# A change to a kernel

A Trainium2 kernel in Tile. Each change is traced through the code before it is run; then its result is given, and at the end why.

## The inputs

The reference program's inputs, by name, type and shape:

~~~text
L0_attn_x: float32 [16, 1024, 256]
L0_attn_ln_gamma: float32 [256]
L0_attn_ln_beta: float32 [256]
L0_attn_Wq: float32 [256, 256]
L0_attn_bq: float32 [256]
L0_attn_Wk: float32 [256, 256]
L0_attn_bk: float32 [256]
L0_attn_Wv: float32 [256, 256]
L0_attn_bv: float32 [256]
L0_attn_Wo: float32 [256, 256]
L0_attn_bo: float32 [256]
L0_ffn_combine_weights: float32 [2048, 8]
L0_ffn_top_idx: int32 [512, 8]
L0_ffn_W1: float32 [8, 256, 1024]
L0_ffn_b1: float32 [8, 1024]
L0_ffn_W2: float32 [8, 1024, 256]
L0_ffn_b2: float32 [8, 256]
L0_c: float32 [16, 256]
L0_wmod: float32 [256, 1536]
~~~

## The kernel

This version passes the check below. Parts that the changes do not touch are left out, as marked.

~~~python
from contextlib import ExitStack
import numpy as np
import concourse.bass as bass
import concourse.tile as tile
from concourse import mybir
from concourse.bass import ts
from concourse.masks import make_identity
from concourse._compat import with_exitstack
F32 = mybir.dt.float32
BF16 = mybir.dt.bfloat16
F32R = mybir.dt.float32r
I32 = mybir.dt.int32
# ... lines 13 to 15 left out
P = 128
EPS = 1e-5
# ... lines 18 to 20 left out
@with_exitstack
def adaln_block_kernel(
    ctx: ExitStack,
    tc: tile.TileContext,
    x: bass.AP,
    ln_gamma: bass.AP,
    ln_beta: bass.AP,
    Wq: bass.AP,
    bq: bass.AP,
    Wk: bass.AP,
    bk: bass.AP,
    Wv: bass.AP,
    bv: bass.AP,
    Wo: bass.AP,
    bo: bass.AP,
    combine: bass.AP,
    top_idx: bass.AP,
    W1: bass.AP,
    b1: bass.AP,
    W2: bass.AP,
    b2: bass.AP,
    cT: bass.AP,
    wmod: bass.AP,
    rope_cos: bass.AP,
    rope_sin: bass.AP,
    out: bass.AP,
):
    nc = tc.nc
    B, L, D = x.shape
    H = 16
    DH = D // H
    KC = D // P
    NT = L // P
    GH = 4
    NG = H // GH
    W = 32
    QC = 512
    NC = L // QC
    TC = QC // P
    scale = 1.0 / float(np.sqrt(DH))
    const = ctx.enter_context(tc.tile_pool(name="const", bufs=1))
    dram = ctx.enter_context(tc.tile_pool(name="dram", bufs=1, space=bass.MemoryType.DRAM))
    ident = const.tile([P, P], F32, name="ident")
    make_identity(nc, ident)
    eps = const.tile([P, NT], F32, name="eps")
    nc.vector.memset(eps, EPS)
    mhalf = const.tile([P, NT], F32, name="mhalf")
    nc.vector.memset(mhalf, -0.5)
    mod_a = dram.tile([B, 3 * D], F32, name="mod_a")
    mod_b = dram.tile([B, 3 * D], F32, name="mod_b")
    with tc.tile_pool(name="mod", bufs=1) as mp, tc.tile_pool(
        name="mod_ps", bufs=2, space=bass.MemoryType.PSUM
    ) as mps:
        c_sb = mp.tile([P, KC, B], F32, name="c_sb")
        nc.sync.dma_start(out=c_sb, in_=cT.rearrange("(k p) b -> p k b", p=P))
        wm = mp.tile([P, KC, 6 * D], F32, name="wm")
        nc.sync.dma_start(out=wm, in_=wmod.rearrange("(k p) n -> p k n", p=P))
        sg = mp.tile([P, KC, B], F32, name="sg")
        nc.scalar.activation(sg, c_sb, AF.Sigmoid)
        nc.vector.tensor_mul(sg, sg, c_sb)
        mod = mp.tile([B, 6 * D], F32, name="mod")
        for n in range(6 * D // 512):
            ps = mps.tile([B, 512], F32, name="ps")
            for k in range(KC):
                nc.tensor.matmul(
                    ps, lhsT=sg[:, k, :], rhs=wm[:, k, ts(n, 512)], start=(k == 0), stop=(k == KC - 1)
                )
            nc.scalar.copy(mod[:, ts(n, 512)], ps)
        for half, dst in ((0, mod_a), (1, mod_b)):
            o = half * 3 * D
            m3 = mod[:, o : o + 3 * D]
            sc, g = m3[:, D : 2 * D], m3[:, 2 * D : 3 * D]
            nc.vector.tensor_scalar_add(sc, sc, 1.0)
            sign = mp.tile([B, D], F32, name="sign")
            nc.vector.tensor_scalar(sign, g, 0.0, 2.0, ALU.is_ge, ALU.mult)
            nc.vector.tensor_scalar_add(sign, sign, -1.0)
            mag = mp.tile([B, D], F32, name="mag")
            nc.vector.tensor_mul(mag, g, sign)
            nc.vector.tensor_scalar_max(mag, mag, 0.25)
            nc.vector.tensor_mul(g, mag, sign)
# ... lines 101 to 106 stand in the diff
        ps_1 = actx.enter_context(tc.tile_pool(name="ps_1", bufs=1, space=bass.MemoryType.PSUM))
        wqk = wts.tile([P, KC, 2, 2, P], F32, name="wqk")
        bcol = wts.tile([P, 2, 2], F32, name="bcol")
        wv_sb = wts.tile([P, KC, D], F32, name="wv_sb")
        wo_sb = wts.tile([P, KC, D], F32, name="wo_sb")
        for dst, src in ((wv_sb, Wv), (wo_sb, Wo)):
            nc.sync.dma_start(out=dst, in_=src.rearrange("(k p) n -> p k n", p=P))
        bo_bc = wts.tile([P, D], F32, name="bo_bc")
        nc.sync.dma_start(out=bo_bc, in_=bo.partition_broadcast(P))
        bvc = wts.tile([P, KC], F32, name="bvc")
        nc.sync.dma_start(out=bvc, in_=bv.rearrange("(k p) -> p k", p=P))
        gam = wts.tile([P, KC], F32, name="gam")
        nc.sync.dma_start(out=gam, in_=ln_gamma)
        bet = wts.tile([P, KC], F32, name="bet")
        nc.sync.dma_start(out=bet, in_=ln_beta)
        cosT = wts.tile([P, L], F32, name="cosT")
        sinT = wts.tile([P, L], F32, name="sinT")
        with tc.tile_pool(name="tab", bufs=1) as tb:
            for n, (wsrc, bsrc) in enumerate(((Wq, bq), (Wk, bk))):
                raw = tb.tile([P, KC, D], F32, name=f"raw{n}", tag=f"raw{n}")
                nc.sync.dma_start(out=raw, in_=wsrc.rearrange("(k p) n -> p k n", p=P))
                for e in range(2):
                    nc.vector.tensor_copy(wqk[:, :, n, e, :], raw[:, :, e::2])
                nc.sync.dma_start(out=bcol[:, n, :], in_=bsrc.rearrange("(p e) -> p e", e=2))
            for dst, src, nm, o in ((cosT, rope_cos, "cos", 0), (sinT, rope_sin, "sin", 1)):
                tab = tb.tile([P, NT, DH], F32, name=f"tab_{nm}", tag=f"tab_{nm}")
                nc.sync.dma_start(out=tab, in_=src)
                for c in range(NC):
                    wide = tb.tile([P, TC, P], F32, name=f"wide_{nm}_{c}", tag="wide")
                    nc.vector.tensor_copy(
                        wide.rearrange("p t (h d) -> p t h d", d=HD),
                        tab[:, ts(c, TC), None, o::2].to_broadcast([P, TC, H, HD]),
                    )
                    pt = ps_1.tile([P, TC, P], F32, name=f"ptab_{nm}_{c}", tag="misc")
                    for i in range(TC):
                        nc.tensor.transpose(pt[:, i, :], wide[:, i, :], ident)
                    nc.scalar.copy(dst[:, ts(c, QC)], pt.rearrange("p t q -> p (t q)"))
        pbo = ps_1.tile([P, D], F32, name="pbo", tag="misc")
        for k in range(KC):
            nc.tensor.matmul(
                pbo,
                lhsT=bvc[:, k : k + 1].to_broadcast([P, P]),
                rhs=wo_sb[:, k, :],
                start=(k == 0),
                stop=(k == KC - 1),
            )
        nc.vector.tensor_tensor(bo_bc, pbo, bo_bc, ALU.add)
        two = actx.enter_context(tc.tile_pool(name="two", bufs=2))
        wk = actx.enter_context(tc.tile_pool(name="wk", bufs=2))
        identb = wts.tile([P, P], BF16, name="identb")
        nc.vector.tensor_copy(identb, ident)
        cmask = wts.tile([P, P], BF16, name="cmask")
        nc.gpsimd.memset(cmask, 0.0)
        nc.gpsimd.affine_select(
            out=cmask, in_=cmask, compare_op=ALU.is_ge, fill=NEG, base=0, pattern=[[-1, P]], channel_multiplier=1
        )
        v_tiles = []
        for n in range(2):
            t = wts.tile([P, NT, H * VW + W - VW], F32, name=f"v_pad{n}", tag=f"v_pad{n}")
            nc.gpsimd.memset(t, 0.0)
            nc.vector.memset(
# ... lines 168 to 174 stand in the diff
        ops_d = [dram.tile([2, H, W, L], F32, name=f"ops{n}", tag=f"ops{n}") for n in range(2)]
        with tc.tile_pool(name="cst", bufs=1) as cp:
            zeros = cp.tile([P, L], F32, name="zeros")
            nc.vector.memset(zeros, 0.0)
            ones = cp.tile([H, L], F32, name="ones")
            nc.vector.memset(ones, 1.0)
            for d in ops_d:
                for n in range(2):
                    for r in range(DH, W):
                        one = n == 1 and r == DH
                        nc.sync.dma_start(out=d[n, :, r, :], in_=ones if one else zeros[0:H, :])
        max_d = [dram.tile([NC, GH, QC], F32, name=f"max{n}", tag=f"max{n}") for n in range(2)]
# ... lines 187 to 237 stand in the diff
                s["xnT", half] = wk.tile([P, KC, QC], F32, name=f"xnT_{b}_{half}", tag="xnT")
            pt = ps_1.tile([P, TC, P], F32, name=f"ptx_{b}_{half}_{k}", tag="misc")
            for i in range(TC):
                nc.tensor.transpose(pt[:, i, :], s["h", half][:, i, ts(k, P)], ident)
            nc.scalar.activation(
                s["xnT", half][:, k, :],
                pt.rearrange("p t q -> p (t q)"),
                AF.Identity,
# ... lines 246 to 259 stand in the diff
                    t, ps, bcol[:, n, e : e + 1], tab[:, ts(half, QC)], ALU.add, ALU.mult
                )
                s["rot", e, f] = t
            if e == 0:
                return
            first, second = s["rot", 0, 0], s["rot", 0, 1]
            nc.gpsimd.tensor_tensor(first, first, s["rot", 1, 1], ALU.subtract)
# ... lines 267 to 393 stand in the diff
                w = (c + 1) * QC - q0
                last = (c + 1) * TC - 1
                if j == 0:
                    acc[c] = ps_1.tile([P, QC], F32, name=f"o_{b}_{G}_{c}", tag="acc")
                for g in range(GH):
                    h = G * GH + g
                    nc.tensor.matmul(
                        acc[c][W * g : W * (g + 1), QC - w : QC],
                        lhsT=v[:, j, h * VW : h * VW + W],
                        rhs=ps[c, j][:, g, 0:w],
                        start=(j == 0),
                        stop=(j == last),
# ... lines 406 to 412 stand in the diff
                    pt = ps_1.tile([P, TC, P], F32, name=f"po_{b}_{G}_{c}", tag="misc")
                    for k in range(TC):
                        nc.tensor.transpose(pt[:, k, :], oT[:, ts(k, P)], ident)
# ... lines 416 to 430 stand in the diff
            s = S[b]
            oTs = {}
            def turn(c, k):
                if k == 0:
                    oTs[c] = wk.tile([P, KC, QC], F32, name=f"onT_{b}_{c}", tag="onT", bufs=1)
                pt = ps_1.tile([P, TC, P], F32, name=f"pn_{b}_{c}_{k}", tag="misc")
# ... lines 437 to 540 stand in the diff
    NF = FF // P
    NCT = C // P
    N = combine.shape[0]
    shift = L.bit_length() - 1
    assert L == 1 << shift
    idx_pool = ctx.enter_context(tc.tile_pool(name="idx_pool", bufs=1))
    fw = ctx.enter_context(tc.tile_pool(name="fw", bufs=2))
    fk = ctx.enter_context(tc.tile_pool(name="fk", bufs=2))
    fps = ctx.enter_context(tc.tile_pool(name="fps", bufs=2, space=bass.MemoryType.PSUM))
    idx = idx_pool.tile([P, NCT, E], I32, name="idx")
    nc.sync.dma_start(out=idx, in_=top_idx.rearrange("(t p) e -> p t e", p=P))
    bidx = idx_pool.tile([P, NCT, E], I32, name="bidx")
    nc.vector.tensor_single_scalar(bidx, idx, shift, ALU.arith_shift_right)
    widx = idx_pool.tile([P, NCT, E], I32, name="widx")
    nc.vector.tensor_scalar_min(widx, idx, float(N - 1))
    idxf = idx_pool.tile([P, NCT, E], F32, name="idxf")
    nc.vector.tensor_copy(idxf, idx)
    b1_sb = idx_pool.tile([P, E, NF], F32, name="b1_sb")
    nc.sync.dma_start(out=b1_sb, in_=b1)
    def gather(dst, table, index):
        nc.gpsimd.indirect_dma_start(
            out=dst,
            out_offset=None,
            in_=table,
            in_offset=bass.IndirectOffsetOnAxis(ap=index, axis=0),
        )
    xg = idx_pool.tile([P, E, NCT, D], F32, name="xg")
    for e in range(E):
        for t in range(NCT):
            gather(xg[:, e, t, :], out[:, :], idx[:, t, e : e + 1])
    for e in range(E):
        w1_sb = fw.tile([P, KC, FF], F32, name=f"w1_{e}", tag="w1")
        nc.sync.dma_start(out=w1_sb, in_=W1[e].rearrange("(k p) f -> p k f", p=P))
        w2_sb = fw.tile([P, NF, D], F32, name=f"w2_{e}", tag="w2")
        nc.sync.dma_start(out=w2_sb, in_=W2[e].rearrange("(k p) d -> p k d", p=P))
        b2_bc = fw.tile([P, D], F32, name=f"b2_{e}", tag="b2")
        nc.sync.dma_start(out=b2_bc, in_=b2[e].partition_broadcast(P))
        modg = fw.tile([P, NCT, 3 * D], F32, name=f"modg_{e}", tag="modg")
        cw = fw.tile([P, NCT, E], F32, name=f"cw_{e}", tag="cw")
        for t in range(NCT):
            gather(modg[:, t, :], mod_b[:, :], bidx[:, t, e : e + 1])
            gather(cw[:, t, :], combine[:, :], widx[:, t, e : e + 1])
        xe = xg[:, e, :, :]
        mv = fk.tile([P, NCT, 2], F32, name=f"fmv_{e}", tag="fmv")
        for t in range(NCT):
            st = fk.tile([P, 6], F32, name=f"fst_{e}_{t}", tag="fst")
            nc.vector.bn_stats(st, xe[:, t, :])
            nc.vector.bn_aggr(mv[:, t, :], st)
        rstd = fk.tile([P, NCT], F32, name=f"frstd_{e}", tag="frstd")
        nc.gpsimd.tensor_tensor(rstd, mv[:, :, 1], eps[:, :NCT], ALU.add)
        nc.gpsimd.tensor_tensor(rstd, rstd, mhalf[:, :NCT], ALU.pow)
        hn = fk.tile([P, NCT, D], F32, name=f"hn_{e}", tag="hn")
        for t in range(NCT):
            nc.vector.tensor_scalar(
                hn[:, t, :], xe[:, t, :], mv[:, t, 0:1], rstd[:, t : t + 1], ALU.subtract, ALU.mult
            )
        nc.vector.tensor_tensor(hn, hn, modg[:, :, D : 2 * D], ALU.mult)
        nc.vector.tensor_tensor(hn, hn, modg[:, :, 0:D], ALU.add)
        hT = fk.tile([P, KC, C], F32, name=f"hT_{e}", tag="hT")
        for k in range(KC):
            pt = fps.tile([P, NCT, P], F32, name=f"fpt_{e}_{k}", tag="fpt")
            for t in range(NCT):
                nc.tensor.transpose(pt[:, t, :], hn[:, t, ts(k, P)], ident)
            nc.vector.tensor_copy(hT[:, k, :], pt.rearrange("p t q -> p (t q)"))
        gT = fk.tile([P, NF, C], F32, name=f"gT_{e}", tag="gT")
        for f in range(NF):
            ph = fps.tile([P, C], F32, name=f"ph_{e}_{f}", tag="ph")
            for k in range(KC):
                nc.tensor.matmul(
                    ph, lhsT=w1_sb[:, k, ts(f, P)], rhs=hT[:, k, :], start=(k == 0), stop=(k == KC - 1)
                )
            nc.scalar.activation(
                gT[:, f, :], ph, AF.Gelu_apprx_tanh, bias=b1_sb[:, e, f : f + 1]
            )
        for t in range(NCT):
            po = fps.tile([P, D], F32, name=f"fo_{e}_{t}", tag="fo")
            for f in range(NF):
                nc.tensor.matmul(
                    po, lhsT=gT[:, f, ts(t, P)], rhs=w2_sb[:, f, :], start=(f == 0), stop=(f == NF - 1)
                )
            y = fk.tile([P, D], F32, name=f"fy_{e}_{t}", tag="fy")
            nc.vector.tensor_tensor(y, po, b2_bc, ALU.add)
            nc.vector.scalar_tensor_tensor(
                y, y, cw[:, t, e : e + 1], modg[:, t, 2 * D : 3 * D], ALU.mult, ALU.mult
            )
            pi = fps.tile([P, P], F32, name=f"pi_{e}_{t}", tag="fpt")
            nc.tensor.transpose(pi, idxf[:, t, e : e + 1].to_broadcast([P, P]), ident)
            same = fk.tile([P, P], F32, name=f"same_{e}_{t}", tag="same")
            nc.vector.tensor_scalar(same, pi, idxf[:, t, e : e + 1], None, ALU.is_equal)
            psum = fps.tile([P, D], F32, name=f"fs_{e}_{t}", tag="fs")
            nc.tensor.matmul(psum, lhsT=same, rhs=y, start=True, stop=True)
            cur = fk.tile([P, D], F32, name=f"cur_{e}_{t}", tag="cur")
            gather(cur, out[:, :], idx[:, t, e : e + 1])
            nc.vector.tensor_tensor(cur, psum, cur, ALU.add)
# ... lines 635 to 640 left out
def rope_tables(L, d):
# ... lines 642 to 644 left out
    a = (np.arange(L, dtype=np.float32)[:, None] * inv[None, :]).astype(np.float64)
    cos = np.repeat(np.cos(a), 2, axis=1)
    sin = np.stack([-np.sin(a), np.sin(a)], axis=-1).reshape(L, d)
    def tiled(t):
        return np.ascontiguousarray(t.astype(np.float32).reshape(L // P, P, d).transpose(1, 0, 2))
    return tiled(cos), tiled(sin)
def laid_out(inputs):
    a = {k: np.asarray(v) for k, v in inputs.items()}
    _, L, D = a["L0_attn_x"].shape
    E, FF = a["L0_ffn_b1"].shape
    cos, sin = rope_tables(L, 16)
# ... lines 656 to 677 left out
def build(arrays):
    import concourse.bacc as bacc
    nc = bacc.Bacc("TRN2", target_bir_lowering=False, num_devices=1)
    args = [
        nc.dram_tensor(n, v.shape, mybir.dt.from_np(v.dtype), kind="ExternalInput").ap()
        for n, v in arrays.items()
    ]
    B, L, D = arrays["in_x_dram"].shape
    args.append(nc.dram_tensor("out_0_dram", (B * L, D), F32, kind="ExternalOutput").ap())
# ... lines 687 to 694 left out
~~~

## The check

Each version is built for the chip and then run in the instruction-level simulator with its race detector on. The run must end, and the outputs must be finite and agree with the reference within bounds. A version can fail by a data race, a semaphore race, a deadlock, NaN or inf, wrong values, a read of memory that it has not written, or a refusal by the build. The simulator fills memory that was never written with NaN and refuses most reads of bytes that still belong to an earlier tile. Tile gives a tile its slot at its first write; tiles of one tag take their slots in the order in which the code first writes them, while other ready work may be reordered; a deadlock over slots is found when the kernel is built.

## Change 1, to the kernel above

~~~diff
--- before.py
+++ after.py
@@ -101,6 +101,14 @@
             nc.sync.dma_start(out=dst[:, :], in_=m3)
     VW = DH + 1
     HD = DH // 2
+    blocks = [(c, j) for c in range(NC) for j in range((c + 1) * TC)]
+    NS = len(blocks)
+    mid = TC
+    MAX_BLOCKS = (
+        [(i, 0) for i in range(TC - 1, -1, -1)]
+        + [(i, 0) for i in range(TC, NT)]
+        + [(i, 1) for i in range(NT - 1, TC - 1, -1)]
+    )
     with ExitStack() as actx:
         wts = actx.enter_context(tc.tile_pool(name="wts", bufs=1))
         ps_s = actx.enter_context(tc.tile_pool(name="ps_s", bufs=3, space=bass.MemoryType.PSUM))
@@ -168,7 +176,7 @@
                 t[:, :, 0 : H * VW].rearrange("p t (h c) -> p t h c", c=VW)[:, :, :, DH : DH + 1], 1.0
             )
             v_tiles.append(t)
-        RING = 4
+        RING = 3
         q_ring, k_ring = (
             [wts.tile([P, L], F32, name=f"{nm}o{n}", tag=f"{nm}o{n}") for n in range(RING)] for nm in "qk"
         )
@@ -187,51 +195,66 @@
         S = [dict() for _ in range(B)]
         def load(b):
             s = S[b]
-            s["x"] = two.tile([P, NT, D], F32, name=f"x_{b}", tag="x", bufs=3)
+            s["x"] = two.tile([P, NT, D], F32, name=f"x_{b}", tag="x", bufs=4)
             nc.sync.dma_start(out=s["x"], in_=x[b].rearrange("(t p) d -> p t d", p=P))
-            s["mod"] = two.tile([P, 3, D], F32, name=f"mod_{b}", tag="mod", bufs=3)
+            s["mod"] = two.tile([P, 3, D], F32, name=f"mod_{b}", tag="mod", bufs=4)
             nc.sync.dma_start(
                 out=s["mod"].rearrange("p a d -> p (a d)"),
                 in_=mod_a[b, :].partition_broadcast(P),
             )
-        def stats(src, name):
-            st = wk.tile([P, TC, 6], F32, name=f"st_{name}", tag=f"st_{name}")
-            mv = wk.tile([P, TC, 2], F32, name=f"mv_{name}", tag=f"mv_{name}")
-            for i in range(TC):
-                nc.vector.bn_stats(st[:, i, :], src[:, i, :])
-                nc.vector.bn_aggr(mv[:, i, :], st[:, i, :])
-            r = wk.tile([P, TC], F32, name=f"rstd_{name}", tag=f"rstd_{name}")
-            nc.gpsimd.tensor_tensor(r, mv[:, :, 1], eps[:, :TC], ALU.add)
-            nc.gpsimd.tensor_tensor(r, r, mhalf[:, :TC], ALU.pow)
-            return mv, r
-        def norm(dst, src, mv, rstd):
-            for i in range(TC):
-                nc.vector.tensor_scalar(
-                    dst[:, i, :], src[:, i, :], mv[:, i, 0:1], rstd[:, i : i + 1], ALU.subtract, ALU.mult
-                )
         def steps_h(b, half):
             s = S[b]
-            bc = [P, TC, D]
             mine = {}
-            def one():
-                mine["x"] = stats(s["x"][:, ts(half, TC), :], "x")
-            def two_():
-                h = wk.tile([P, TC, D], F32, name=f"h_{b}_{half}", tag="h")
-                s["h", half] = h
-                norm(h, s["x"][:, ts(half, TC), :], *mine["x"])
-                nc.gpsimd.tensor_tensor(h, h, s["mod"][:, 1:2, :].to_broadcast(bc), ALU.mult)
-                nc.gpsimd.tensor_tensor(h, h, s["mod"][:, 0:1, :].to_broadcast(bc), ALU.add)
-            def three():
+            def stat(of, i):
+                if i == 0:
+                    mine["st"] = wk.tile([P, TC, 6], F32, name=f"st_{of}_{b}_{half}", tag="st")
+                src = s["x"][:, half * TC + i, :] if of == "x" else s["h", half][:, i, :]
+                nc.vector.bn_stats(mine["st"][:, i, :], src)
+            def whole(of):
+                mv = wk.tile([P, TC, 2], F32, name=f"mv_{of}_{b}_{half}", tag="mv")
+                for i in range(TC):
+                    nc.vector.bn_aggr(mv[:, i, :], mine["st"][:, i, :])
+                mine["r"] = wk.tile([P, TC], F32, name=f"rstd_{of}_{b}_{half}", tag="rstd")
+                nc.vector.tensor_scalar(mine["r"], mv[:, :, 1], EPS, -0.5, ALU.add, ALU.pow)
+                mine["n"] = wk.tile([P, TC], F32, name=f"nmr_{of}_{b}_{half}", tag="nmr")
+                nc.vector.scalar_tensor_tensor(mine["n"], mv[:, :, 0], -1.0, mine["r"], ALU.mult, ALU.mult)
+            def norm(of, u):
+                if of == "x" and u == 0:
+                    s["h", half] = wk.tile([P, TC, D], F32, name=f"h_{b}_{half}", tag="h")
                 h = s["h", half]
-                mine["h"] = stats(h, "h")
-                xh = s["x"][:, ts(half, TC), :]
-                r = wk.tile([P, TC, D], F32, name=f"r_{b}_{half}", tag="r", bufs=1)
-                nc.gpsimd.tensor_tensor(r, h, bo_bc[:, None, :].to_broadcast(bc), ALU.add)
-                nc.gpsimd.tensor_tensor(r, r, s["mod"][:, 2:3, :].to_broadcast(bc), ALU.mult)
-                nc.gpsimd.tensor_tensor(xh, xh, r, ALU.add)
-            def four():
-                norm(s["h", half], s["h", half], *mine["h"])
-            return [one, two_, three, four]
+                for i in (2 * u, 2 * u + 1):
+                    nc.scalar.activation(
+                        h[:, i, :],
+                        s["x"][:, half * TC + i, :] if of == "x" else h[:, i, :],
+                        AF.Identity,
+                        bias=mine["n"][:, i : i + 1],
+                        scale=mine["r"][:, i : i + 1],
+                    )
+            def row(n):
+                return (bo_bc[:, None, :] if n is None else s["mod"][:, n : n + 1, :]).to_broadcast([P, 2, D])
+            def turn(u, n, op):
+                h = s["h", half][:, ts(u, 2), :]
+                nc.gpsimd.tensor_tensor(h, h, row(n), op)
+            def rest(u, n, op):
+                if n is None and u == 0:
+                    mine["rest"] = wk.tile([P, TC, D], F32, name=f"r_{b}_{half}", tag="r", bufs=1)
+                r = mine["rest"][:, ts(u, 2), :]
+                nc.gpsimd.tensor_tensor(r, s["h", half][:, ts(u, 2), :] if n is None else r, row(n), op)
+            def onto(u):
+                xh = s["x"][:, half * TC + 2 * u : half * TC + 2 * u + 2, :]
+                nc.gpsimd.tensor_tensor(xh, xh, mine["rest"][:, ts(u, 2), :], ALU.add)
+            return (
+                [lambda i=i: stat("x", i) for i in range(TC)]
+                + [lambda: whole("x")]
+                + [lambda u=u: norm("x", u) for u in range(2)]
+                + [lambda u=u: turn(u, 1, ALU.mult) for u in range(2)]
+                + [lambda u=u: turn(u, 0, ALU.add) for u in range(2)]
+                + [lambda i=i: stat("h", i) for i in range(TC)]
+                + [lambda: (whole("h"), rest(0, None, ALU.add))]
+                + [lambda: rest(1, None, ALU.add)]
+                + [lambda u=u: (norm("h", u), rest(u, 2, ALU.mult)) for u in range(2)]
+                + [lambda u=u: onto(u) for u in range(2)]
+            )
         def step_xT(b, half, k):
             s = S[b]
             if k == 0:
@@ -246,14 +269,17 @@
                 bias=bet[:, k : k + 1],
                 scale=gam[:, k : k + 1],
             )
-        def step_qk(b, half, n, e):
+        def step_qk(b, half, n, e, k):
             s = S[b]
             xt = s["xnT", half]
-            ps = ps_1.tile([P, QC], F32, name=f"pqk_{b}_{half}_{n}_{e}", tag="misc")
-            for k in range(KC):
-                nc.tensor.matmul(
-                    ps, lhsT=wqk[:, k, n, e, :], rhs=xt[:, k, :], start=(k == 0), stop=(k == KC - 1)
-                )
+            if k == 0:
+                s["ps"] = ps_1.tile([P, QC], F32, name=f"pqk_{b}_{half}_{n}_{e}", tag="misc")
+            ps = s["ps"]
+            nc.tensor.matmul(
+                ps, lhsT=wqk[:, k, n, e, :], rhs=xt[:, k, :], start=(k == 0), stop=(k == KC - 1)
+            )
+            if k < KC - 1:
+                return
             for f, tab in enumerate((cosT, sinT)):
                 t = wk.tile([P, QC], F32, name=f"rot_{b}_{half}_{n}_{e}_{f}", tag=f"rot{e}{f}")
                 nc.vector.scalar_tensor_tensor(
@@ -267,127 +293,135 @@
             nc.gpsimd.tensor_tensor(second, second, s["rot", 1, 0], ALU.add)
             for o, t in ((0, first), (HD, second)):
                 nc.sync.dma_start(out=ops_d[b % 2][n, :, o : o + HD, ts(half, QC)], in_=t)
-        def step_v(b, half, u):
+        def step_v(b, t):
             s = S[b]
-            xt = s["xnT", half]
-            pv = ps_1.tile([P, 2, D], F32, name=f"pv_{b}_{half}_{u}", tag="misc")
-            for i in range(2):
-                for k in range(KC):
-                    nc.tensor.matmul(
-                        pv[:, i, :],
-                        lhsT=xt[:, k, ts(2 * u + i, P)],
-                        rhs=wv_sb[:, k, :],
-                        start=(k == 0),
-                        stop=(k == KC - 1),
-                    )
-            t0 = half * TC + 2 * u
+            xt = s["xnT", t // TC]
+            if t % 2 == 0:
+                s["ps"] = ps_1.tile([P, 2, D], F32, name=f"pv_{b}_{t}", tag="misc")
+            pv = s["ps"]
+            for k in range(KC):
+                nc.tensor.matmul(
+                    pv[:, t % 2, :],
+                    lhsT=xt[:, k, ts(t % TC, P)],
+                    rhs=wv_sb[:, k, :],
+                    start=(k == 0),
+                    stop=(k == KC - 1),
+                )
+            if t % 2 == 0:
+                return
             nc.scalar.copy(
-                v_tiles[b % 2][:, t0 : t0 + 2, 0 : H * VW].rearrange("p t (h c) -> p t h c", c=VW)[
+                v_tiles[b % 2][:, t - 1 : t + 1, 0 : H * VW].rearrange("p t (h c) -> p t h c", c=VW)[
                     :, :, :, 0:DH
                 ],
                 pv.rearrange("p t (h d) -> p t h d", d=DH),
             )
         def prepare(b):
-            steps = []
-            for half in range(NC):
-                steps += [lambda half=half, k=k: step_xT(b, half, k) for k in range(KC)]
-                for n in range(2):
-                    steps += [lambda half=half, n=n, e=e: step_qk(b, half, n, e) for e in range(2)]
-            for half in range(NC):
-                steps += [lambda half=half, u=u: step_v(b, half, u) for u in range(TC // 2)]
-            return steps
-        def at(b, G):
+            return (
+                [[lambda half=half, k=k: step_xT(b, half, k) for k in range(KC)] for half in range(NC)],
+                [
+                    [
+                        lambda half=half, n=n, e=e, k=k: step_qk(b, half, n, e, k)
+                        for n in range(2)
+                        for e in range(2)
+                        for k in range(KC)
+                    ]
+                    for half in range(NC)
+                ],
+                [lambda t=t: step_v(b, t) for t in range(NT)],
+            )
+        def slot(b, G):
             return (b * NG + G) % RING
         def operands(b, G):
             src = ops_d[b % 2]
             for n, ring in enumerate((q_ring, k_ring)):
                 nc.sync.dma_start(
-                    out=ring[at(b, G)],
+                    out=ring[slot(b, G)],
                     in_=src[n, G * GH : (G + 1) * GH, :, :].rearrange("h d t -> (h d) t"),
                 )
         def maxima(b, G):
             mt = {}
-            q, k = q_ring[at(b, G)], k_ring[at(b, G)]
+            q, k = q_ring[slot(b, G)], k_ring[slot(b, G)]
             def block(i, c):
                 half = i // TC
                 if half not in mt:
                     mt[half] = wk.tile([P, half + 1, GH, TC], F32, name=f"mt_{b}_{G}_{half}", tag=f"mt{half}")
                 w = min(QC, (i + 1) * P - c * QC)
                 diag = c == half
-                sc = [
-                    ps_s.tile([P, 2, QC], F32, name=f"m_{b}_{G}_{i}_{c}_{pair}", tag="s") for pair in range(2)
-                ]
-                for h in range(GH):
-                    rows = slice(W * h, W * (h + 1))
-                    nc.tensor.matmul(
-                        sc[h // 2][:, h % 2, 0:w],
-                        lhsT=q[rows, ts(i, P)],
-                        rhs=k[rows, c * QC : c * QC + w],
-                        start=True,
-                        stop=not diag,
-                    )
-                if diag:
-                    for h in range(GH):
+                def products(pair):
+                    sc = ps_s.tile([P, 2, QC], F32, name=f"m_{b}_{G}_{i}_{c}_{pair}", tag="s")
+                    for hh in range(2):
+                        rows = slice(W * (2 * pair + hh), W * (2 * pair + hh + 1))
                         nc.tensor.matmul(
-                            sc[h // 2][:, h % 2, w - P : w], lhsT=identb, rhs=cmask, start=False, stop=True
+                            sc[:, hh, 0:w],
+                            lhsT=q[rows, ts(i, P)],
+                            rhs=k[rows, c * QC : c * QC + w],
+                            start=True,
+                            stop=not diag,
                         )
-                for pair in range(2):
+                    return sc
+                def rest(pair, sc):
+                    if diag:
+                        for hh in range(2):
+                            nc.tensor.matmul(
+                                sc[:, hh, w - P : w], lhsT=identb, rhs=cmask, start=False, stop=True
+                            )
                     nc.vector.tensor_reduce(
                         mt[half][:, c, 2 * pair : 2 * pair + 2, i % TC],
-                        sc[pair][:, :, 0:w],
+                        sc[:, :, 0:w],
                         AX.X,
                         ALU.max,
                         negate=True,
                     )
+                return products, rest
+            def both():
+                t = mt[1]
+                nc.vector.tensor_tensor(t[:, 0], t[:, 0], t[:, 1], ALU.min)
             def place(half):
-                t = mt[half]
-                if half:
-                    nc.vector.tensor_tensor(t[:, 0], t[:, 0], t[:, 1], ALU.min)
                 n = GH * TC
                 pt = ps_1.tile([n, P], F32, name=f"pm_{b}_{G}_{half}", tag="misc")
-                nc.tensor.transpose(pt, t[:, 0].rearrange("p h t -> p (h t)"), ident)
+                nc.tensor.transpose(pt, mt[half][:, 0].rearrange("p h t -> p (h t)"), ident)
                 mr = wk.tile([n, P], F32, name=f"mr_{b}_{G}_{half}", tag="mr")
                 nc.scalar.copy(mr, pt)
                 d = max_d[G % 2]
                 nc.sync.dma_start(out=d[half].rearrange("h (t p) -> (h t) p", p=P), in_=mr)
                 nc.sync.dma_start(out=q[DH::W, ts(half, QC)], in_=d[half])
-            units = [lambda i=i, c=c: block(i, c) for i in range(NT) for c in range(i // TC + 1)]
-            return units, place
+            units = [block(*u) for u in MAX_BLOCKS]
+            return units, both, place
         def attend(b, G):
             s = S[b]
             acc, ps = {}, {}
-            q, k = q_ring[at(b, G)], k_ring[at(b, G)]
+            q, k = q_ring[slot(b, G)], k_ring[slot(b, G)]
             def scores(c, j):
                 q0 = max(c * QC, j * P)
                 w = (c + 1) * QC - q0
-                sc = [
-                    ps_s.tile([P, 2, QC], F32, name=f"s_{b}_{G}_{c}_{j}_{pair}", tag="s") for pair in range(2)
-                ]
-                for h in range(GH):
-                    rows = slice(W * h, W * (h + 1))
-                    nc.tensor.matmul(
-                        sc[h // 2][:, h % 2, 0:w],
-                        lhsT=k[rows, ts(j, P)],
-                        rhs=q[rows, q0 : q0 + w],
-                        start=True,
-                        stop=True,
-                    )
-                p = wk.tile([P, GH, QC], F32, name=f"p_{b}_{G}_{c}_{j}", tag="p", bufs=3)
-                for pair in range(2):
-                    nc.scalar.activation(
-                        p[:, 2 * pair : 2 * pair + 2, 0:w], sc[pair][:, :, 0:w], AF.Exp, scale=scale
-                    )
-                if j * P >= c * QC:
-                    nc.gpsimd.affine_select(
-                        out=p[:, :, 0:P],
-                        in_=p[:, :, 0:P],
-                        compare_op=ALU.is_ge,
-                        fill=0.0,
-                        base=0,
-                        pattern=[[0, GH], [1, P]],
-                        channel_multiplier=-1,
-                    )
-                ps[c, j] = p
+                def products(pair):
+                    sc = ps_s.tile([P, 2, QC], F32, name=f"s_{b}_{G}_{c}_{j}_{pair}", tag="s")
+                    for hh in range(2):
+                        rows = slice(W * (2 * pair + hh), W * (2 * pair + hh + 1))
+                        nc.tensor.matmul(
+                            sc[:, hh, 0:w],
+                            lhsT=k[rows, ts(j, P)],
+                            rhs=q[rows, q0 : q0 + w],
+                            start=True,
+                            stop=True,
+                        )
+                    return sc
+                def rest(pair, sc):
+                    if pair == 0:
+                        ps[c, j] = wk.tile([P, GH, QC], F32, name=f"p_{b}_{G}_{c}_{j}", tag="p", bufs=3)
+                    p = ps[c, j]
+                    nc.scalar.activation(p[:, 2 * pair : 2 * pair + 2, 0:w], sc[:, :, 0:w], AF.Exp, scale=scale)
+                    if pair == 1 and j * P >= c * QC:
+                        nc.gpsimd.affine_select(
+                            out=p[:, :, 0:P],
+                            in_=p[:, :, 0:P],
+                            compare_op=ALU.is_ge,
+                            fill=0.0,
+                            base=0,
+                            pattern=[[0, GH], [1, P]],
+                            channel_multiplier=-1,
+                        )
+                return products, rest
             def values(c, j):
                 v = v_tiles[b % 2]
                 q0 = max(c * QC, j * P)
@@ -406,7 +440,7 @@
                     )
             def finish(c):
                 if G == 0:
-                    s["o", c] = wk.tile([P, TC, D], F32, name=f"o_{b}_{c}", tag=f"o{c}", bufs=1)
+                    s["o", c] = wk.tile([P, TC, D], F32, name=f"o_{b}_{c}", tag=f"o{c}")
                 oT = wk.tile([P, QC], F32, name=f"oT_{b}_{G}_{c}", tag="oT")
                 nc.scalar.copy(oT, acc[c])
                 def turn():
@@ -416,15 +450,12 @@
                     p4 = pt.rearrange("p t (g c) -> p t g c", c=W)
                     rden = wk.tile([P, TC, GH], F32, name=f"rden_{b}_{G}_{c}", tag="rden")
                     nc.vector.reciprocal(rden, p4[:, :, :, DH])
-                    for k in range(TC):
-                        nc.vector.tensor_tensor(
-                            s["o", c][:, k, G * GH * DH : (G + 1) * GH * DH].rearrange(
-                                "p (g d) -> p g d", d=DH
-                            ),
-                            p4[:, k, :, 0:DH],
-                            rden[:, k, :, None].to_broadcast([P, GH, DH]),
-                            ALU.mult,
-                        )
+                    nc.vector.tensor_tensor(
+                        s["o", c][:, :, G * GH * DH : (G + 1) * GH * DH].rearrange("p t (g d) -> p t g d", d=DH),
+                        p4[:, :, :, 0:DH],
+                        rden[:, :, :, None].to_broadcast([P, TC, GH, DH]),
+                        ALU.mult,
+                    )
                 return turn
             return scores, values, finish
         def project(b):
@@ -437,104 +468,136 @@
                 for i in range(TC):
                     nc.tensor.transpose(pt[:, i, :], s["o", c][:, i, ts(k, P)], ident)
                 nc.scalar.copy(oTs[c][:, k, :], pt.rearrange("p t q -> p (t q)"))
-            def out_(c, u):
-                t0 = c * TC + 2 * u
-                po = ps_1.tile([P, 2, D], F32, name=f"pw_{b}_{t0}", tag="misc")
-                for i in range(2):
-                    for k in range(KC):
-                        nc.tensor.matmul(
-                            po[:, i, :],
-                            lhsT=oTs[c][:, k, ts(2 * u + i, P)],
-                            rhs=wo_sb[:, k, :],
-                            start=(k == 0),
-                            stop=(k == KC - 1),
-                        )
+            def out_(c, t):
+                t0 = c * TC + t
+                if t % 2 == 0:
+                    s["pw"] = ps_1.tile([P, 2, D], F32, name=f"pw_{b}_{t0}", tag="misc")
+                po = s["pw"]
+                for k in range(KC):
+                    nc.tensor.matmul(
+                        po[:, t % 2, :],
+                        lhsT=oTs[c][:, k, ts(t, P)],
+                        rhs=wo_sb[:, k, :],
+                        start=(k == 0),
+                        stop=(k == KC - 1),
+                    )
+                if t % 2 == 0:
+                    return
                 y = wk.tile([P, 2, D], F32, name=f"y_{b}_{t0}", tag="y")
                 nc.vector.tensor_tensor(y, po, s["mod"][:, 2:3, :].to_broadcast([P, 2, D]), ALU.mult)
-                nc.gpsimd.tensor_tensor(y, y, s["x"][:, t0 : t0 + 2, :], ALU.add)
+                nc.gpsimd.tensor_tensor(y, y, s["x"][:, t0 - 1 : t0 + 1, :], ALU.add)
                 nc.sync.dma_start(
-                    out=out[b * L + t0 * P : b * L + (t0 + 2) * P, :].rearrange("(t p) d -> p t d", p=P),
+                    out=out[b * L + (t0 - 1) * P : b * L + (t0 + 1) * P, :].rearrange("(t p) d -> p t d", p=P),
                     in_=y,
                 )
             return [
-                [lambda c=c, k=k: turn(c, k) for k in range(KC)]
-                + [lambda c=c, u=u: out_(c, u) for u in range(TC // 2)]
+                ([lambda c=c, k=k: turn(c, k) for k in range(KC)], [lambda c=c, t=t: out_(c, t) for t in range(TC)])
                 for c in range(NC)
             ]
-        blocks = [(c, j) for c in range(NC) for j in range((c + 1) * TC)]
-        NS = len(blocks)
-        mid = TC
         extra = [[] for _ in range((B + 1) * NG * NS)]
         def spread(items, first, last):
             for n, item in enumerate(items):
                 extra[first + n * (last - first) // len(items)].append(item)
+        pairs = [G * NS + n for G in range(NG) for n in (2, mid + 2, mid + 4, mid + 6)]
+        def doubles(items, first):
+            for n, item in enumerate(items):
+                extra[first[n // 2] + n % 2].append(item)
         order = actx.enter_context(tc.manual_schedule(engines=ORDERED))
         load(0)
-        first_h = steps_h(0, 0) + steps_h(0, 1)
-        for item in first_h + prepare(0):
+        for item in steps_h(0, 0) + steps_h(0, 1):
+            item()
+        turns, turned, vs = prepare(0)
+        for half in range(NC):
+            for item in turns[half] + turned[half]:
+                item()
+        for item in vs:
             item()
         load(1)
+        load(2)
         operands(0, 0)
         operands(0, 1)
-        units, place = maxima(0, 0)
-        for n, unit in enumerate(units):
-            unit()
+        units, both, place = maxima(0, 0)
+        hs = steps_h(1, 0) + steps_h(1, 1)
+        for n, (products, rest) in enumerate(units):
+            tiles = [products(pair) for pair in range(2)]
+            for pair in range(2):
+                rest(pair, tiles[pair])
             if n == TC:
                 place(0)
+            for item in hs[n * len(hs) // NS : (n + 1) * len(hs) // NS]:
+                item()
+        both()
         place(1)
         for b in range(B):
             at0 = b * NG * NS
+            at = lambda n, items: extra[at0 + n].extend(items)
             if b + 1 < B:
-                if b == 0:
-                    spread(steps_h(1, 0) + steps_h(1, 1), at0, at0 + 8)
-                spread(prepare(b + 1), at0 + 8 if b == 0 else at0 + 1, at0 + 31)
-                if b + 2 < B:
-                    extra[at0 + 30].append(lambda b=b: load(b + 2))
-                    spread(steps_h(b + 2, 0) + steps_h(b + 2, 1), at0 + 32, at0 + 48)
+                turns, turned, vs = prepare(b + 1)
+                at(0, turns[0])
+                at(mid, turns[1])
+                doubles(turned[0] + turned[1], [at0 + n for n in pairs[:8]])
+                doubles(vs, [at0 + n for n in pairs[12:]])
+            if b > 0:
+                first = 2 * NS if b + 1 < B else 0
+                for c in range(NC):
+                    pn, pw = project(b - 1)[c]
+                    at(first + c * mid, pn)
+                    doubles(pw, [at0 + n for n in pairs if n > first][2 * c : 2 * c + 2])
+            if b + 1 == B:
+                pn, pw = project(b)[0]
+                for n, item in enumerate(pn):
+                    at(NG * NS - 6 + n, [item])
+                doubles(pw, [at0 + n for n in pairs[14:]])
+            if b + 2 < B:
+                spread(steps_h(b + 2, 0) + steps_h(b + 2, 1), at0 + mid + 2, at0 + NG * NS)
+            if b + 3 < B:
+                at(NG * NS - 10, [lambda b=b: load(b + 3)])
             for G in range(NG):
                 nb, nG = (b, G + 2) if G + 2 < NG else (b + 1, G + 2 - NG)
                 if nb < B:
-                    extra[at0 + G * NS + 9].append(lambda nb=nb, nG=nG: operands(nb, nG))
-            spread(project(b)[0], at0 + (NG - 1) * NS + mid + 3, at0 + NG * NS - 1)
-            spread(project(b)[1], at0 + NG * NS + 3, at0 + NG * NS + 8)
-        later = None
+                    at(G * NS + 4, [lambda nb=nb, nG=nG: operands(nb, nG)])
+        behind = None
         for b in range(B):
             for G in range(NG):
                 nb, nG = (b, G + 1) if G + 1 < NG else (b + 1, 0)
-                units, place = maxima(nb, nG) if nb < B else ([], None)
+                units, both, place = maxima(nb, nG) if nb < B else ([], None, None)
                 scores, values, finish = attend(b, G)
                 for n, (c, j) in enumerate(blocks):
-                    scores(c, j)
-                    if n == 0:
-                        if later:
-                            later[0]()
-                            turn = later[1]()
-                    else:
+                    products, rest = scores(c, j)
+                    m_products, m_rest = units[n] if units else (None, None)
+                    def burst(pair):
+                        sc = products(pair)
+                        mx = m_products(1 - pair) if units else None
+                        rest(pair, sc)
+                        if units:
+                            m_rest(1 - pair, mx)
+                    burst(0)
+                    if not units:
+                        burst(1)
+                    if n == 0 and behind:
+                        if behind[2]:
+                            behind[2](1)
+                        behind[0](*blocks[-1])
+                        turn = behind[1](1)
+                    elif n > 0:
+                        if n == mid and place:
+                            place(0)
                         values(*blocks[n - 1])
                         if n == mid:
                             turn = finish(0)
                     if units:
-                        units[n]()
-                    if n == 1:
-                        if b or G:
-                            turn()
-                    elif n == mid + 1:
+                        burst(1)
+                    if n == mid + 1 or n == 1 and behind:
                         turn()
-                    elif place and n == mid:
-                        place(0)
                     for item in extra[(b * NG + G) * NS + n]:
                         item()
-                    if n == 0 and later and later[2]:
-                        later[2]()
-                later = (
-                    lambda values=values: values(*blocks[-1]),
-                    lambda finish=finish: finish(1),
-                    (lambda place=place: place(1)) if place else None,
-                )
-        later[0]()
-        later[1]()()
-        for n in range(NS):
-            for item in extra[B * NG * NS + n]:
+                    if n == NS - 1 and both:
+                        both()
+                behind = values, finish, place
+        behind[0](*blocks[-1])
+        behind[1](1)()
+        for items in project(B - 1)[1]:
+            for item in items:
                 item()
     C, E = top_idx.shape
     FF = W1.shape[2]
~~~

### Trace

1. The diff, in order.
   - `blocks`, `NS`, `mid` move up, and `MAX_BLOCKS` reorders the maxima.
   - `RING` goes from 4 to 3 (tags qo/ko).
   - Tags x and mod go to bufs=4.
   - `steps_h` is cut fine: tags st, mv, rstd, nmr, h, r. Its affine moves to ScalarE and its pow to VectorE.
   - `step_qk` is split per k, and `step_v` per t. Each holds a `misc` tile in `s["ps"]` across calls.
   - `maxima` and `attend` are split per pair (tags s, p, mt0, mt1), with a separate `both`.
   - Tags o0/o1 lose bufs=1, and the divide becomes one 4-D VectorE instruction.
   - `out_` is split per t (`s["pw"]`, misc). `project` returns two lists per c.
   - Placement changes to `pairs`, `doubles` and `at`. The main loop uses `burst` and `behind`.

2. Sizes. `rope_tables(L, 16)` gives DH=16, so D=256, KC=2, HD=8 and VW=17. `mt[1]` and the two pairs st 0/1 fit NC=2, so L=1024, NT=8, TC=4, NS=4+8=12, mid=4, NG=4. `load(2)` is unconditional and indexes `S[2]`, so B is at least 3.

3. Does RING=3 overwrite live operands? Group g reads slot g%3 for scores and (g+1)%3 for maxima. `operands` for g+2 is issued at n=4 of g and takes slot (g-1)%3. The last reader of g-1's slot is its scores at n=11. The K rows and Q rows of g+2 are first read by maxima in g+1. `place(1)` of g runs at n=0 of g and writes its own slot. This closes.

4. Maxima order. `MAX_BLOCKS` is (3,0),(2,0),(1,0),(0,0), then (4..7,0), then (7..4,1). At n=4 `place(0)` runs after n=3's `burst(1)`, so all 16 columns of `mt[0][:,0]` are written. Half 1 is complete at n=11, and `both()` comes after it. `place(1)` follows at n=0 of the next group, after `burst(0)` of block (0,0), which reads only q columns 0..511. Columns 512..1023 are first read at n=4. This closes.

5. PSUM. Tag s is [P,2,512] F32, two banks, times 3 = 6. misc and acc take one bank each: 8 in all, which is the eight banks the Trainium skill gives. Within a burst two s tiles are alive, one of scores and one of maxima, and both are read before the next burst. In the preliminary loop two are alive. Three slots suffice.

6. SBUF, roughly per partition. wts is about 60 KiB (rings 24, v_pads 18.4). x is 32 and mod 12. wk is about 88 (p 24, o 16, rot 16, h 8, xnT 8, and the rest). That makes about 195 KiB, and `cst` adds 8 while it is open, against the 208 usable that the Trainium skill names under SBUF size, so there is about 5 KiB of margin.

7. New operands. `norm` gives ScalarE [P,1] bias and scale in SBUF, both written by `whole` before it. GpSimd operands (`turn`, `rest`, `onto`) are all in SBUF. The divide reads p4 from PSUM and rden from SBUF, so only one input is in PSUM. These are legal.

8. Is a split misc tile crossed by another one? misc has bufs=1. `doubles` places items at first and first+1, with offsets (2,3),(6,7),(8,9),(10,11). Other misc users sit at n=0 (`place(1)`, extras), n=1 (`turn`), n=4 (`place(0)`, extras) and n=5 (`turn`). None falls inside a pair: in-pair (2,3) runs extras only. In the last b, pn is at 42 and 43 and pw at 44..47. This closes for misc.

9. Is onT, which also has one slot, crossed? The diff leaves `oTs[c] = wk.tile([P, KC, QC], ..., tag="onT", bufs=1)` alone. Take b=1 with b+1<B, so `first = 2 * NS` = 24.
   - c=0: `at(first + c * mid, pn)` puts both `turn(0,k)` at 24.
   - c=0: pairs above 24 begin 26, 30, 32, 34, and [0:2] is 26, 30. pw has four items, at 26, 27, 30 and 31.
   - c=1: pn goes at 24+4 = 28, and pw at 32, 33, 34, 35.
   So `oTs[1]` is first written at 28, while `out_(0,2)` and `out_(0,3)` at 30 and 31 still read `oTs[0]` by `lhsT=oTs[c][:, k, ts(t, P)]`.

10. Can the slot be had another way? At 28, `turn(1,0)` writes misc tile pn_0_1_0 by transposes, and then `nc.scalar.copy(oTs[c][:, k, :], ...)` needs the onT slot. That slot is released only after the matmuls of `out_(0,2)` and `out_(0,3)`. Those write misc tile pw_0_2, which comes after pn_0_1_0 in misc order. misc has one slot, freed only by the very copy that waits. The cycle is copy → onT release → pw_0_2 → misc release → copy. Reordering of ready work does not break it, since tiles of one tag are first written in code order. The in-between tiles (po at 29) queue behind the same misc slot.

11. Does the last b avoid it? There first=0: pn c=1 is at 4, and pw c=0 is at 2, 3, 6 and 7. The same cross occurs. The old `spread(project(b)[0])` finished c=0 before c=1 began, so it had none.

12. Other single slots. r (bufs=1): in `steps_h`, `onto` of half 0 precedes `rest` of half 1 in list order, so it closes. Tag o now has two slots. `project(b-1)` reads `s["o"]` of b-1 at 24..28 of b while b's own o is filling, and b+1's come later, so it closes. x has 4 slots: at b, tile b-1 is held until 35, and `load(b+3)` comes at 38, so it closes.

13. Forecast. The onT cycle is certain on every schedule with B≥3, and it is found when slots are assigned in the build, before any run. No race or wrong value can come ahead of it. Reported as a slot deadlock, it belongs to D.

Verdict before the run: it deadlocks (chance of passing: 3 in 100).

### Result

The version deadlocked.

~~~text
DeadlockException: Deadlock detected!
Tile x_4_3628 (needed by I-3629, InstDMACopy from kernel.py::199) is waiting for a slot of tag 'x' of pool 'two' (bufs=4); all of that tag's slots are held by x_0_299, x_1_521, x_2_525, x_3_2018.
Tile mod_4_3630 (needed by I-3631, InstDMACopy from kernel.py::201) is waiting for a slot of tag 'mod' of pool 'two' (bufs=4); all of that tag's slots are held by mod_0_301, mod_1_523, mod_2_527, mod_3_2020.
Tile pn_0_1_1_3293 (needed by I-3294, InstMatmult from kernel.py::469) is waiting for a slot of tag 'misc' of pool 'ps_1' (bufs=1); all of that tag's slots are held by pn_0_1_0_3287.
Tile onT_0_1_3286 (needed by I-3292, InstTensorCopy from kernel.py::470) is waiting for a slot of tag 'onT' of pool 'wk' (bufs=1); all of that tag's slots are held by onT_0_0_3141.
If the tiles on a line above must be live at the same time, raise bufs= for their tag or give some of them another tag.
  line 756, in kernel: r = run_bass_kernel_spmd(build(arrays), [arrays], core_ids=[0])
  line 750, in build: with tile.TileContext(nc) as tc:
~~~

## Trying a fix

Steps 9 to 11 found it: onT_0_1 waits on onT_0_0, and pn_0_1_1 on misc held by pn_0_1_0. The x_4 and mod_4 waits follow from project(0) stalling. Moving c=1's pn eight places on clears both placements without the 4 KiB of another onT slot.

~~~diff
--- before.py
+++ after.py
@@ -542,5 +542,5 @@
                 for c in range(NC):
                     pn, pw = project(b - 1)[c]
-                    at(first + c * mid, pn)
+                    at(first + 2 * c * mid, pn)
                     doubles(pw, [at0 + n for n in pairs if n > first][2 * c : 2 * c + 2])
             if b + 1 == B:
~~~

The second turn pair now runs at 32, or at 8 in the last b, after out_(0,3) at 31 or 7 and before out_(1,0) at the same place. No misc pair is crossed, and x_0 and mod_0 are last read at 35, before the load at 38. No tile is added. The remaining risk is a value fault that the deadlock hid. Chance of passing: 85 in 100.

The patched version was refused by the build.

~~~text
DOES NOT COMPILE: (TensorScalarPtr: I-314)Source Kernel "build:"File "kernel.py",line 218 [INTERNAL_ERROR] [NCC_IXCG864] ISA check failed
 6# 0x0000558C1BF6F59B in bin/walrus_driver
[cut]
~~~

### A second try, on top of the first

The slot deadlock is gone: the message now comes from the compiler back end, and the refusal that the deadlock hid shows. It names TensorScalarPtr I-314 at line 218 and NCC_IXCG864, an ISA check; its end is cut. Counting from the loads at 199 and 201, line 218 is the `nc.vector.tensor_scalar` of `whole`, with EPS, -0.5, ALU.add and ALU.pow. Two constants with a strided-free input are ordinary: the `sign` line passes two to VectorE as well. What no passing VectorE line printed has is ALU.pow, the likely fault; the kernel before the change raised to the power on GpSimd. A repair has to supply rstd by an accepted instruction. The two GpSimd lines with `eps` and `mhalf` are proven in the kernel and still stand in the FFN part. No other printed VectorE line uses pow.

~~~diff
--- before.py
+++ after.py
@@ -216,5 +216,6 @@
                     nc.vector.bn_aggr(mv[:, i, :], mine["st"][:, i, :])
                 mine["r"] = wk.tile([P, TC], F32, name=f"rstd_{of}_{b}_{half}", tag="rstd")
-                nc.vector.tensor_scalar(mine["r"], mv[:, :, 1], EPS, -0.5, ALU.add, ALU.pow)
+                nc.gpsimd.tensor_tensor(mine["r"], mv[:, :, 1], eps[:, :TC], ALU.add)
+                nc.gpsimd.tensor_tensor(mine["r"], mine["r"], mhalf[:, :TC], ALU.pow)
                 mine["n"] = wk.tile([P, TC], F32, name=f"nmr_{of}_{b}_{half}", tag="nmr")
                 nc.vector.scalar_tensor_tensor(mine["n"], mv[:, :, 0], -1.0, mine["r"], ALU.mult, ALU.mult)
~~~

GpSimd computes the same add and power over [P, TC] in SBUF, with constants written at the start and wide enough, NT being 8. No tile is added. VectorE's nmr line now waits for GpSimd, whose queue holds only earlier work in code order, so no cycle should arise. The risk left is another refusal or a value fault behind the first, or rejection of a different instruction than pow. Chance of passing: 86 in 100.

The patched version passed the check.

The run confirms that the moved turns end the deadlock and that the replaced VectorE instruction was the refused one; it does not isolate `ALU.pow`. The patched version was not run on a chip. The patch cures both faults for the check. It gives up the c=1 turns' overlap with c=0's `out_` and the pow's move to VectorE; a second `onT` slot could keep that overlap. "eight places on" is false: four, 28 to 32. "strided-free" is false: `mv[:, :, 1]` steps by two. That GpSimd's queue keeps code order was not shown: the definition of `ORDERED`, which `tc.manual_schedule` takes as its engines, is among the lines left out.

## Why change 1 failed

With `bufs=1`, the first write of a tag's next tile waits for the last reader of the tile before it, and the work that waits must not hold another slot that the reader needs. This comes from the stated slot rules. The kernel before the change ended every c=0 item of `spread(project(b)[0], ...)` before c=1 began.

The second rule is that an engine must accept the whole instruction, operation included. The build's ISA check applies it after slots are assigned, so the deadlock hid it. Before the change GpSimd did this pow.

On a chip. The build stops while the instructions are being ordered, so no program exists and nothing reaches a chip.

The trace in hindsight. Steps 9 and 10 decided the first result. Step 10 named the later `pw_0_2` as the blocked misc tile. The message lists `pn_0_1_1` as the next waiter, which stands before it in the same queue and leaves the cycle as described. Step 1 noted that the pow moved to VectorE, but step 7 went through the operands of other instructions and did not ask whether VectorE takes this one; the refusal came from there. Step 2's L=1024 was inferred from NC=2. Step 6 gave the two `v_pad` tiles 18.4 KiB; with its sizes they take 17.9. The failing version itself never ran, so its race and value closures in steps 3 to 7 were not run. The patched version passed with the ring, maxima order and buffer counts as the change set them.

To carry over. When interleaved work lists replace sequential ones, list for each tag the item at which a tile is first written and the items of the last readers of the tiles that then hold all of that tag's slots. If the write comes first, check whether the work that waits holds a slot that the reader needs, or under `tc.manual_schedule` stands ahead of it on a listed engine, directly or through work that must come before the reader. When an instruction moves to another engine, check its operation there as well as its operands, since an earlier build failure can hide a refusal.
